# A change to a kernel

A Trainium2 kernel in raw Bass. Each change is traced through the code before it is run; then its result is given, and at the end why.

## The inputs

From the reference program:

~~~python
kernel_name = 'mk_macaron_d2_jaxref_r8_bc55f7'
~~~

The reference program's inputs, by name, type and shape:

~~~text
L0_attn_x: float32 [8, 512, 128]
L0_attn_Wq: float32 [1024, 128]
L0_attn_Wk: float32 [1024, 128]
L0_attn_Wv: float32 [1024, 128]
L0_attn_Wo: float32 [128, 1024]
L0_attn_bo: float32 [128]
L0_ffn_w_gate: float32 [352, 128]
L0_ffn_w_up: float32 [352, 128]
L0_ffn_w_down: float32 [128, 352]
L1_attn_w_qkv: float32 [6, 128, 384]
L1_attn_w_out: float32 [6, 128, 128]
L1_attn_b_out: float32 [6, 128]
L1_attn_gamma: float32 [6, 128]
L1_attn_beta: float32 [6, 128]
L1_ffn_Wg: float32 [8, 128]
L1_ffn_W1: float32 [8, 256, 128]
L1_ffn_W2: float32 [8, 256, 128]
L1_ffn_W3: float32 [8, 128, 256]
~~~

## The kernel

This version passes the check below. Parts that the changes do not touch are left out, as marked.

~~~python
from contextlib import ExitStack
import concourse.bass as bass
from concourse import mybir
F32 = mybir.dt.float32
I32 = mybir.dt.int32
F16 = mybir.dt.float16
ALU = mybir.AluOpType
ACT = mybir.ActivationFunctionType
AX = mybir.AxisListType
ds = bass.ds
P = 128
NB = 8
TPB = 4
SEQ = TPB * P
NT = NB * TPB
HEADS, DH = 16, 64
PAIRS = HEADS // 2
UPP = 2 * TPB
# ... lines 19 to 21 left out
E = 8
# ... lines 23 to 25 left out
NTILES = 2 * NT + 8
# ... lines 27 to 29 left out
SM_EPS = 1e-10
W_ATTN = 64.0
# ... lines 32 to 35 left out
class Chain:
    def __init__(self, eng, sem, base=0):
        self.eng, self.sem, self.base, self.n = eng, sem, base, 0
    def link(self, ins):
        self.n += 1
        ins.then_inc(self.sem, 1)
        self.eng.wait_ge(self.sem, self.base + self.n)
LN_LINKS = 15
FP4_LINKS = 8
def ln_stats(nc, ch, src, w, summed=False):
# ... lines 46 to 80 left out
        last = p.tensor_tensor(y, y, s, ALU.mult)
        ch.link(last)
def ln_apply(nc, src, dst, w, first=0):
    for t in range(src.shape[1]):
        c = slice(first + t, first + t + 1)
        last = nc.vector.tensor_scalar(dst[:, t, :], src[:, t, :], w["mean"][:, c], w["rstd"][:, c], ALU.subtract, ALU.mult)
# ... lines 87 to 97 left out
    ch.link(nc.vector.tensor_reduce(amax, blk(src), AX.X, ALU.max, apply_absolute_value=True))
# ... lines 99 to 109 left out
def ln_scratch(sb, tag, n=TPB):
    return {"stats": sb(f"{tag}_stats", [P, n, 6]), **{x: sb(f"{tag}_{x}", [P, n]) for x in ("mean", "gap", "var", "rstd", "tmp")}}
class Scope:
    def __init__(self, nc, ctx, tag):
        self.nc, self.ctx, self.tag, self.sems = nc, ctx, tag, []
    def sb(self, name, shape, dt=F32):
        return self.ctx.enter_context(self.nc.sbuf_tensor(f"{self.tag}_{name}", shape, dt))
    def bank(self, name, n=1):
        shape = [P, 512] if n == 1 else [P, n, 512]
        return self.ctx.enter_context(self.nc.psum_tensor(f"{self.tag}_{name}", shape, F32))
    def sem(self, name):
        self.sems.append(self.ctx.enter_context(self.nc.semaphore(f"{self.tag}_{name}")))
        return self.sems[-1]
def clear_spent(sp, mem):
    for sem in mem["spent"]:
        sp.sem_clear(sem)
def load_stage(nc, mem, dram):
    with ExitStack() as ctx:
# ... lines 128 to 136 left out
        zeroed, loaded, chain, q_done, dq_done, turned = (
            s.sem(n) for n in ("zeroed", "loaded", "chain", "q_done", "dq_done", "turned"))
        REST = INTER - 2 * P
        with nc.Block() as block:
            @block.sync
            def _(sp):
# ... lines 143 to 152 left out
                for i, name in enumerate(("wqT", "wkT", "wvT")):
                    sp.dma_start(mem["w_attn"][:, i, :], dram[name]).then_inc(mem["attn_w_loaded"], 16)
                sp.dma_start(mem["woT"][:], dram["woT"].rearrange("(g k) n -> k g n", k=P)).then_inc(mem["attn_w_loaded"], 16)
                sp.dma_start(mem["bo"][:], dram["bo"].to_broadcast([P, P])).then_inc(mem["attn_w_loaded"], 16)
            @block.scalar
            def _(act):
# ... lines 159 to 169 left out
                act.dma_start(mem["boutb"][:], dram["b_out"].to_broadcast([P, DEPTH, P])).then_inc(mem["l1_w_loaded"], 16)
# ... lines 171 to 175 left out
            def _(pool):
                ident = mem["ident"]
                nc.gpsimd.memset(ident[:], 0.0).then_inc(dq_done, 1)
# ... lines 179 to 204 left out
                        last = nc.tensor.transpose(banks[i][:, j * P:(j + 1) * P], src[:, j * P:(j + 1) * P], mem["ident"][:])
                    last.then_inc(turned, 1)
        mem["spent"] = s.sems
def ffn_stage(nc, mem, tag, splits=()):
    UT = 2
    UPG = 4
    GT = UT * UPG
    UNITS = NT // UT
    with ExitStack() as ctx:
# ... lines 214 to 229 left out
        (chain, xg_done, xq_done, x_turned, xqT_ready, gu_done, silu_done, h_done, hg_done, hq_done, h_turned,
         hqT_ready, down_done, added, padded, w_scaled, w_hi) = (s.sem(n) for n in (
# ... lines 232 to 234 left out
        HALF = GT * P // 2
        with nc.Block() as block:
# ... lines 237 to 240 left out
            def _(dve):
# ... lines 242 to 250 left out
                def add(n):
                    dve.wait_ge(down_done, n)
                    xt = mem["x"][:, (n - 1) * UT:n * UT, :]
                    nc.vector.scalar_tensor_tensor(out=xt, in0=down[:, 0:UT * P].rearrange("p (t d) -> p t d", d=P), scalar=0.5,
                                                   in1=xt, op0=ALU.mult, op1=ALU.add).then_inc(added, 1)
# ... lines 256 to 275 left out
            def _(pool):
# ... lines 277 to 284 left out
                for n in range(UNITS):
# ... lines 286 to 289 left out
                    nc.gpsimd.tensor_tensor(
# ... lines 291 to 293 left out
                        .to_broadcast([P, UT, INTER // BLK, BLK]), ALU.mult).then_inc(hq_done, 1)
                    if n % UPG == 0 and n + UPG < UNITS:
                        x_part(n // UPG + 1)
                    if n < len(splits):
                        src, hi, lo, scale = splits[n]
# ... lines 299 to 301 left out
            def _(act):
# ... lines 303 to 308 left out
                def x_out(g, k):
                    for j in range(2):
                        act.wait_ge(x_turned, 2 * g + j + 1)
                        nc.scalar.copy(xqT[k][:, j * HALF:(j + 1) * HALF], turn_x[:]).then_inc(xqT_ready, 1)
                x_out(0, 0)
                silu_gate(0)
                for n in range(UNITS):
# ... lines 316 to 323 left out
                    if n < len(splits):
                        src, hi, lo, scale = splits[n]
                        if n == 0:
                            act.wait_ge(mem["moe_w_loaded"], 16 * 4)
                        nc.scalar.mul(src, src, scale).then_inc(w_scaled, 1)
                        act.wait_ge(w_scaled, n + 1)
                        nc.scalar.copy(hi, src).then_inc(w_hi, 1)
                h_out(UNITS - 1)
            @block.tensor
            def _(pe):
# ... lines 334 to 339 left out
                def turn(g):
                    pe.wait_ge(xq_done, g + 1)
                    for j in range(2):
                        if j or g:
                            pe.wait_ge(xqT_ready, 2 * g + j)
                        for t in range(GT // 2):
                            c = j * HALF + t * P
                            last = nc.tensor.transpose(turn_x[:, t * P:(t + 1) * P], xq[:, c:c + P], mem["ident"][:])
                        last.then_inc(x_turned, 1)
                def way_down(n):
# ... lines 350 to 353 left out
                    for t in range(UT):
                        for j in range(3):
                            last = nc.tensor.transpose(turn_h[:, t, j * P:(j + 1) * P], hq[i][:, t, j * P:(j + 1) * P],
                                                       mem["ident"][:])
                    last.then_inc(h_turned, 1)
                    pe.wait_ge(hqT_ready, n + 1)
                    if n:
                        pe.wait_ge(added, n)
# ... lines 362 to 370 left out
                for n in range(UNITS):
                    g, v = divmod(n, UPG)
# ... lines 373 to 383 left out
def norm_stage(nc, mem, tag, splits, w_loaded):
    with ExitStack() as ctx:
# ... lines 386 to 389 left out
        chain, xn_done, t_done, x_hi, x_lo, w_scaled, w_hi = (
            s.sem(n) for n in ("chain", "xn_done", "t_done", "x_hi", "x_lo", "w_scaled", "w_hi"))
        xTb = [s.sb(f"xTb{i}", [P, SEQ]) for i in range(2)]
        with nc.Block() as block:
# ... lines 394 to 397 left out
            def _(dve):
                ch = Chain(dve, chain)
                ln_stats(nc, ch, mem["x"][:], lnw)
                for b in range(NB):
                    dve.wait_ge(t_done, b + 1)
                    ln_apply(nc, mem["x"][:, b * TPB:(b + 1) * TPB, :], xn[b % 2][:], lnw, b * TPB).then_inc(xn_done, 1)
            @block.scalar
            def _(act):
                def weights_high(splits, first):
                    for src, hi, lo, scale in splits:
                        nc.scalar.mul(src, src, scale).then_inc(w_scaled, 1)
                    for i, (src, hi, lo, scale) in enumerate(splits):
                        act.wait_ge(w_scaled, first + i + 1)
                        nc.scalar.copy(hi, src).then_inc(w_hi, 1)
                act.wait_ge(*w_loaded)
                weights_high(splits, 0)
                for b in range(NB):
                    cols = slice(b * SEQ, (b + 1) * SEQ)
                    act.wait_ge(t_done, b + 3)
                    act.wait_ge(x_lo, b + 1)
                    nc.scalar.copy(xTb[b % 2][:], turned[b % 2][:])
                    nc.scalar.copy(mem["xT"][:, 0, cols], turned[b % 2][:]).then_inc(x_hi, 1)
            @block.gpsimd
            def _(pool):
                def weights_low(splits, first):
                    for i, (src, hi, lo, scale) in enumerate(splits):
                        pool.wait_ge(w_hi, first + i + 1)
                        nc.gpsimd.tensor_tensor(lo, src, hi, ALU.subtract)
                weights_low(splits, 0)
                nc.gpsimd.sem_inc(x_lo, 2)
                for b in range(NB):
                    cols = slice(b * SEQ, (b + 1) * SEQ)
                    pool.wait_ge(x_hi, b + 3)
                    nc.gpsimd.tensor_tensor(mem["xT"][:, 1, cols], xTb[b % 2][:], mem["xT"][:, 0, cols], ALU.subtract)\
                      .then_inc(x_lo, 1)
            @block.tensor
            def _(pe):
                nc.tensor.sem_inc(t_done, 2)
                nc.tensor.sem_inc(x_hi, 2)
                for b in range(NB):
                    pe.wait_ge(xn_done, b + 1)
                    pe.wait_ge(x_hi, b + 1)
                    for t in range(TPB):
                        last = nc.tensor.transpose(turned[b % 2][:, t * P:(t + 1) * P], xn[b % 2][:, t, :], mem["ident"][:])
                    last.then_inc(t_done, 1)
        mem["spent"] = s.sems
def attn_stage(nc, mem, tag):
    with ExitStack() as ctx:
        s = Scope(nc, ctx, tag)
# ... lines 447 to 528 stand in the diff
                for g in range(PAIRS_ALL):
                    for head in range(2):
                        if g >= 2:
                            pool.wait_ge(sums_done, g - 1)
                        acc = psum[g % 2][:, head, :]
                        pool.wait_ge(exp_done, 8 * g + 4 * head + 2)
                        nc.gpsimd.tensor_tensor(acc, pT[g % 2][:, head, 0, :], pT[g % 2][:, head, 1, :], ALU.add).then_inc(chain, 1)
                        links += 1
                        pool.wait_ge(chain, links)
                        pool.wait_ge(exp_done, 8 * g + 4 * head + 3)
                        nc.gpsimd.tensor_tensor(acc, acc, pT[g % 2][:, head, 2, :], ALU.add).then_inc(chain, 1)
                        links += 1
                        pool.wait_ge(chain, links)
                        pool.wait_ge(exp_done, 8 * g + 4 * head + 4)
                        nc.gpsimd.tensor_tensor(acc, acc, pT[g % 2][:, head, 3, :], ALU.add).then_inc(added, 1)
                    if g % PAIRS == 3:
                        xt = mem["x"][:, g // PAIRS * TPB:(g // PAIRS + 1) * TPB, :]
                        nc.gpsimd.tensor_tensor(xt, xt, mem["bo"][:].unsqueeze(1).to_broadcast([P, TPB, P]), ALU.add)\
# ... lines 547 to 636 stand in the diff
                    if i == 0 and g >= 2:
                        act.wait_ge(pv_done, g - 1)
                        act.wait_ge(added, 2 * (g - 1))
                    nc.scalar.activation(pT[g % 2][:, head, kt, :], turned[i % 2][:], ACT.Exp).then_inc(exp_done, 1)
# ... lines 641 to 696 stand in the diff
                    nc.tensor.matmul(turned[i % 2][:], kh[k][:, head, tile], both[k][:, 0, head, :], start=True, stop=False)
                    nc.tensor.matmul(turned[i % 2][:], kl[k][:, head, tile], both[k][:, 1, head, :], start=False, stop=True)\
                      .then_inc(t_done, 1)
                def project(g, which):
                    b, pair = divmod(g, PAIRS)
# ... lines 702 to 737 stand in the diff
                    if pair == 0 and g:
# ... lines 739 to 769 stand in the diff
    CT = CB * TPB
    CHUNKS = NB // CB
    RING = 3
    YS = 4
    DESTS = 5
    GROUPS = NTILES // TPB
    PAIRS_ALL = NTILES // 2
    with ExitStack() as ctx:
        s = Scope(nc, ctx, tag)
        lnw = ln_scratch(s.sb, "ln", NT)
        if summed:
            lnw["stats"] = mem["x_stats"]
        rows = mem["rows"]
        xTb = [s.sb(f"xTb{i}", [P, SEQ]) for i in range(2)]
        wide = [P, CT, E]
        logits = s.sb("logits", [P, NT, E])
        rest, key, is1, is2, at1, at2 = (s.sb(n, wide) for n in ("rest", "key", "is1", "is2", "at1", "at2"))
        place = s.sb("place", wide)
        chosen = [s.sb(f"chosen{i}", wide, F16) for i in range(2)]
        v1, v2, k1, ex, p1 = (s.sb(n, [P, CT]) for n in ("v1", "v2", "k1", "ex", "p1"))
        before = s.sb("before", [P, CHUNKS + 1, E], F16)
        here = s.sb("here", [P, E])
        slot, slot_f = s.sb("slot", [P, 2, NT], I32), s.sb("slot_f", [P, 2, CT])
        earlier, ones = s.sb("earlier", [P, P], F16), s.sb("ones", [P, P], F16)
        step_i, step = s.sb("step_i", [P, E + NTILES], I32), s.sb("step", [P, E + NTILES])
        pad = s.sb("pad", [P, ROW])
        count_i = s.sb("count_i", [1, E], I32)
        need, start = s.sb("need", [1, 2 * E]), [s.sb(f"start{i}", [1, 2 * E]) for i in range(2)]
        reach, first = s.sb("reach", [1, NTILES, E]), s.sb("first", [1, NTILES, E])
        of, since, cap = s.sb("of", [1, NTILES]), s.sb("since", [1, NTILES]), s.sb("cap", [1, 1])
        tile_expert, tile_row = s.sb("tile_expert", [1, NTILES], I32), s.sb("tile_row", [1, NTILES], I32)
        xin = [s.sb(f"xin{i}", [P, TPB, ROW]) for i in range(RING)]
        x16 = [s.sb(f"x16_{i}", [P, 2, SEQ], F16) for i in range(2)]
        silu = [s.sb(f"silu{i}", [P, EH]) for i in range(3)]
        g = [s.sb(f"g{i}", [P, EH]) for i in range(4)]
        g16 = [s.sb(f"g16_{i}", [P, 2, 2 * EH], F16) for i in range(4)]
# ... lines 806 to 812 left out
        turned, count_bank, logit_bank, rank_bank, total = h[0:2], h[2], gt, y, h[0:2]
        (chain, consts, pool_chain, xn_done, t_done, x_out, l_done, l_out, copied, gap_done, ex_done, sel_done, rank_done, slot_done,
         summed_up, counted, count_out, padded, scattered) = (s.sem(n) for n in (
             "chain", "consts", "pool_chain", "xn_done", "t_done", "x_out", "l_done", "l_out", "copied", "gap_done", "ex_done",
             "sel_done", "rank_done", "slot_done", "summed_up", "counted", "count_out", "padded", "scattered"))
        x_turned, x_hi, x_lo, hid_done, silu_done, g_done, g_turned, g_hi, g_lo, y_done, y_half, y_out, dest_done, added, both = (
            s.sem(n) for n in ("x_turned", "x_hi", "x_lo", "hid_done", "silu_done", "g_done", "g_turned", "g_hi", "g_lo",
                               "y_done", "y_half", "y_out", "dest_done", "added", "both"))
        x_in = [s.sem(f"x_in{i}") for i in range(RING)]
        scat = [s.sem(f"scat{i}") for i in range(YS)]
        y_loaded = [s.sem(f"y_loaded{b}") for b in range(NB)]
# ... lines 824 to 826 left out
        live = lambda q: 0 <= q < PAIRS_ALL
        parts = lambda q: y[q % 2][:].rearrange("p (t a d) -> p t a d", t=2, a=2)
        with nc.Block() as block:
            @block.sync
            def _(sp):
# ... lines 832 to 845 left out
                for n in range(GROUPS):
                    if n >= RING:
                        sp.wait_ge(g_done, TPB * (n - RING + 1))
                        sp.wait_ge(x_turned, n - RING + 1)
                        sp.wait_ge(dest_done, n - RING + 1)
                    found = ahead.pop(0)
                    for t in range(TPB):
                        sp.dma_start(xin[n % RING][:, t, :], dram_rows[ds(found[t], P), :]).then_inc(x_in[n % RING], 16)
                    if n + 2 < GROUPS:
                        ahead.append(rows_of(n + 2))
                for i in range(YS):
                    sp.wait_ge(scat[i], 32 * (PAIRS_ALL // YS))
                by_token = dram_y.rearrange("(k b t p) d -> p b k t d", k=2, b=NB, t=TPB)
                for b in range(NB):
                    for k in range(2):
                        sp.dma_start(rows[k][:, tiles(b), 0:P], by_token[:, b, k, :, :]).then_inc(y_loaded[b], 16)
                if out is None:
                    return
                for b in range(NB):
                    sp.wait_ge(added, b + 1)
                    sp.dma_start(out[:, tiles(b), :], mem["x"][:, tiles(b), :]).then_inc(mem["stored"], 16)
            @block.gpsimd
            def _(pool):
                nc.gpsimd.memset(earlier[:], 1.0)
                nc.gpsimd.memset(ones[:], 1.0)
# ... lines 871 to 875 left out
                for k in range(2):
                    nc.gpsimd.memset(rows[k][:, :, P:ROW], 0.0)
# ... lines 878 to 883 left out
                for k in range(2):
                    nc.gpsimd.iota(rows[k].bitcast(I32)[:, :, P:P + 1], pattern=[[P, NT], [1, 1]], base=DUMP + k * NT * P,
# ... lines 886 to 888 left out
                for c in range(CHUNKS):
                    pool.wait_ge(slot_done, c + 1)
                    pool.wait_ge(copied, CB * (c + 1))
                    for t in range(c * CT, (c + 1) * CT):
                        for k in range(2):
                            nc.gpsimd.indirect_dma_start(dram_rows, bass.IndirectOffsetOnAxis(slot[:, k, t:t + 1], 0), rows[k][:, t, :],
# ... lines 895 to 902 left out
            def _(dve):
# ... lines 904 to 914 left out
                def gate(c):
# ... lines 916 to 920 left out
                    v.tensor_tensor(v2[:], v2[:], v1[:], ALU.subtract).then_inc(gap_done, 1)
# ... lines 922 to 938 left out
                def norm(c):
                    part = {n: a[:, chunk(c)] for n, a in lnw.items()}
# ... lines 941 to 946 left out
                def x_low(n):
                    dve.wait_ge(x_hi, n + 1)
                    nc.vector.tensor_tensor(x16[n % 2][:, 1, :], xb[:], x16[n % 2][:, 0, :], ALU.subtract).then_inc(x_lo, 1)
                def dests(n):
                    dve.wait_ge(x_in[n % RING], 16 * TPB * (n // RING + 1))
# ... lines 952 to 960 left out
                def g_low(q):
                    dve.wait_ge(g_hi, q + 1)
                    nc.vector.tensor_tensor(g16[q % 4][:, 1, :], gt[q % 2][:], g16[q % 4][:, 0, :], ALU.subtract).then_inc(g_lo, 1)
# ... lines 964 to 1012 left out
                for b in range(NB):
                    xt = mem["x"][:, tiles(b), :]
                    dve.wait_ge(both, b + 1)
                    v.scalar_tensor_tensor(out=xt, in0=total[b % 2][:].rearrange("p (t d) -> p t d", d=P), scalar=0.5 / W_MOE ** 2, in1=xt,
                                           op0=ALU.mult, op1=ALU.add).then_inc(added, 1)
                    if sums:
                        dve.wait_ge(added, b + 1)
# ... lines 1020 to 1022 left out
            def _(act):
                for b in range(NB + 1):
                    if b < NB:
                        act.wait_ge(xn_done, b + 1)
                        nc.scalar.copy(rows[1][:, tiles(b), 0:P], rows[0][:, tiles(b), 0:P]).then_inc(copied, 1)
                        act.wait_ge(t_done, b + 1)
# ... lines 1029 to 1043 left out
                def silu_of(j):
                    act.wait_ge(hid_done, j + 1)
                    nc.scalar.activation(silu[j % 3][:], h[j % 3][:, 0:EH], ACT.Silu, scale=1.0 / W_MOE).then_inc(silu_done, 1)
# ... lines 1047 to 1066 left out
            def _(pe):
# ... lines 1068 to 1087 left out
                for b in range(NB + 1):
                    if b < NB:
# ... lines 1090 to 1093 left out
                            last = nc.tensor.transpose(turned[b % 2][:, t * P:(t + 1) * P], rows[0][:, b * TPB + t, 0:P], mem["ident"][:])
                        last.then_inc(t_done, 1)
# ... lines 1096 to 1108 left out
                nc.tensor.matmul(count_bank[:, 0:E], ones[:], before[:, CHUNKS, :], start=True, stop=True).then_inc(counted, 1)
                def turn_x(n):
                    pe.wait_ge(x_in[n % RING], 16 * TPB * (n // RING + 1))
# ... lines 1112 to 1114 left out
                        last = nc.tensor.transpose(xb[:, t * P:(t + 1) * P], xin[n % RING][:, t, 0:P], mem["ident"][:])
# ... lines 1116 to 1174 left out
                for b in range(NB):
                    pe.wait_ge(y_loaded[b], 32)
                    if b >= 2:
                        pe.wait_ge(added, b - 1)
                    whole = total[b % 2][:].rearrange("p (t d) -> p t d", d=P)
                    for k in range(2):
                        last = nc.tensor.matmul(whole, mem["ident"][:], rows[k][:, tiles(b), 0:P], start=(k == 0), stop=(k == 1))
                    last.then_inc(both, 1)
        mem["spent"] = s.sems
def linear_attn_stage(nc, mem, tag):
    with ExitStack() as ctx:
# ... lines 1186 to 1200 left out
        (chain, xn_done, th_done, hT_done, q_done, k_done, qmax_done, kmax_done, eq_done, ek_done, inv_done, et_done,
         eqT_done, m_done, ms_done, g_done, gs_done, f_done, fs_done, o_done, y_done, biased, stats_done, pool_chain,
         rstd_done) = (s_.sem(n) for n in (
# ... lines 1204 to 1206 left out
        live = lambda s: 0 <= s < STEPS
# ... lines 1208 to 1210 left out
        with nc.Block() as block:
# ... lines 1212 to 1215 left out
            def _(dve):
                ch = Chain(dve, chain)
                ln_stats(nc, ch, mem["x"][:], lnw_x, summed=True)
                def pair_stats(s):
                    pair = slice(batch(s).start, batch(s + 1).stop)
# ... lines 1221 to 1234 left out
                for s in SLOTS:
# ... lines 1236 to 1245 left out
                    if live(s):
                        dve.wait_ge(k_done, s + 1)
                        nc.vector.tensor_reduce(kmax[:, s % 4, :], kb[:].rearrange("p (t c) -> p t c", c=P), AX.X, ALU.max,
                                                negate=True).then_inc(kmax_done, 1)
# ... lines 1250 to 1285 left out
            def _(act):
                act.wait_ge(mem["l1_w_loaded"], 16 * 6)
                for s in SLOTS:
# ... lines 1289 to 1291 left out
                    if live(s + 1):
                        l = (s + 1) // NB
                        act.wait_ge(th_done, s + 2)
                        nc.scalar.activation(hT[(s + 1) % 6][:], th[:], ACT.Identity, bias=mem["betaT"][:, l:l + 1],
                                             scale=mem["gammaT"][:, l:l + 1]).then_inc(hT_done, 1)
# ... lines 1297 to 1331 left out
                            last = nc.tensor.transpose(th[:, tiles[t]], xn[(s + 1) % 4][:, t, :], mem["ident"][:])
# ... lines 1333 to 1351 left out
                            last = nc.tensor.transpose(etb[:, tiles[t]], eq[(s - 1) % 2][:, tiles[t]], mem["ident"][:])
# ... lines 1353 to 1380 left out
def macaron_kernel(nc, dram, out, stages):
    with ExitStack() as ctx:
# ... lines 1383 to 1385 left out
        mem = {
            "x": s.sb("x", [P, NT, P]), "ident": s.sb("ident", [P, P]),
            "rank": s.sb("rank", [P, E]), "x_stats": s.sb("x_stats", [P, NT, 6]),
            "wguT": s.sb("wguT", [P, 2 * INTER]), "wdT": s.sb("wdT", [P, INTER_PAD]),
            "woT": s.sb("woT", [P, PAIRS, P]), "bo": s.sb("bo", [P, P]),
            "w12T": s.sb("w12T", [P, E, 2 * EH]), "w12_16": s.sb("w12_16", [P, 2, E, 2 * EH], F16),
# ... lines 1392 to 1406 left out
        w_attn, w_attn16, w12, w12_16 = (mem[n] for n in ("w_attn", "w_attn16", "w12T", "w12_16"))
# ... lines 1408 to 1448 left out
~~~

## The check

Each version is built for the chip and then run in the instruction-level simulator with its race detector on. The run must end, and the outputs must be finite and agree with the reference within bounds. A version can fail by a data race, a semaphore race, a deadlock, NaN or inf, wrong values, a read of memory that it has not written, or a refusal by the build. The simulator fills memory that was never written with NaN and refuses most reads of bytes that still belong to an earlier tile.

## Change 1, to the kernel above

~~~diff
--- before.py
+++ after.py
@@ -447,82 +447,81 @@
         PAIRS_ALL = NB * PAIRS
         RING = 3
         M_UNIT = 64.0
+        HALF = SEQ // 2
+        QUAD = P // 4
         both = [s.sb(f"both{i}", [P, 2, 2, SEQ], F16) for i in range(RING)]
         kh = [s.sb(f"kh{i}", [P, 2, SEQ], F16) for i in range(RING)]
         kl = [s.sb(f"kl{i}", [P, 2, SEQ], F16) for i in range(RING)]
-        part = [s.sb(f"part_{n}", [P, 2, SEQ], F16) for n in "qk"]
-        vv = [s.sb(f"v{i}", [P, TPB, P]) for i in range(4)]
+        head_of = [[s.sb(f"high_{n}{i}", [P, SEQ], F16) for i in range(2)] for n in "qk"]
+        rest_of = [s.sb(f"low_{n}", [P, SEQ], F16) for n in "qk"]
+        vv = [s.sb(f"v{i}", [P, TPB, P]) for i in range(2)]
         pT = [s.sb(f"pT{i}", [P, 2, TPB, SEQ]) for i in range(2)]
         psum = [mem["w_attn"][:, i, :].rearrange("p (h q) -> p h q", h=2) for i in range(2)]
-        total, rinv = mem["w_attn"][:, 2, 0:SEQ], mem["w_attn"][:, 2, SEQ:2 * SEQ]
-        nmax = [s.sb(f"nmax{i}", [P, P]) for i in range(2)]
-        mrow = [s.sb(f"mrow{i}", [TPB, P], F16) for i in range(2)]
-        oT = [s.sb(f"oT{i}", [P, SEQ]) for i in range(2)]
-        ones = mem["spare"][:, 0:DH]
+        total, packed, rinv = mem["w_attn"][:, 2, 0:HALF], mem["w_attn"][:, 2, HALF:SEQ], mem["w_attn"][:, 2, SEQ:2 * SEQ]
+        nmax = s.sb("nmax", [P, UPP])
+        mrow = s.sb("mrow", [UPP, P], F16)
+        oT = s.sb("oT", [P, SEQ])
+        ones = mem["spare"][:, 0:QUAD]
         score = [s.bank(f"score{i}") for i in range(2)]
         turned = [s.bank(f"turned{i}") for i in range(2)]
         pv, sums, proj, out = (s.bank(n) for n in ("pv", "sums", "proj", "out"))
-        (set_up, proj_done, hi_done, lo_done, v_out, s_done, s_read, t_done, exp_done, chain, added, sums_done, total_done,
-         rinv_done, pv_done, o_done, out_done, biased, x_added) = (s.sem(n) for n in (
-             "set_up", "proj_done", "hi_done", "lo_done", "v_out", "s_done", "s_read", "t_done", "exp_done", "chain",
-             "added", "sums_done", "total_done", "rinv_done", "pv_done", "o_done", "out_done", "biased", "x_added"))
-        s_in = [s.sem(f"s_in{i}") for i in range(RING)]
-        t_in = [s.sem(f"t_in{i}") for i in range(RING)]
-        m_in = [s.sem(f"m_in{i}") for i in range(2)]
-        S_DMAS, T_DMAS = 8, 2
+        max_bank = sums[0:UPP, HALF:HALF + P]
+        (set_up, qk_done, v_done, hi_done, lo_done, v_out, s_done, s_read, m_done, m_out, m_in, t_done, exp_done, chain, added,
+         sums_done, total_done, packed_done, rinv_in, pv_done, o_done, out_done, biased, x_added) = (s.sem(n) for n in (
+             "set_up", "qk_done", "v_done", "hi_done", "lo_done", "v_out", "s_done", "s_read", "m_done", "m_out", "m_in", "t_done",
+             "exp_done", "chain", "added", "sums_done", "total_done", "packed_done", "rinv_in", "pv_done", "o_done", "out_done",
+             "biased", "x_added"))
+        q_in = [s.sem(f"q_in{i}") for i in range(RING)]
+        k_in = [s.sem(f"k_in{i}") for i in range(RING)]
+        Q_DMAS, K_DMAS, R_DMAS = 4, 6, 4
         halves = (slice(0, DH), slice(DH, P))
         live = lambda g: 0 <= g < PAIRS_ALL
         PERIODS = range(-2, PAIRS_ALL + 2)
-        def bank_use(g, j):
-            if g < 0:
-                return j if j < 2 else j - 1
-            if g == PAIRS_ALL - 1:
-                return 9 + 10 * g
-            return 9 + 10 * g + j
-        UNIT_USE = (0, 1, 3, 4, 6, 7, 8, 9)
-        TURN_USE = (5, 2)
-        score_use = lambda g, i: bank_use(g - 1, UNIT_USE[i])
-        turn_use = lambda g, head: bank_use(g - 1 + head, TURN_USE[head])
         with nc.Block() as block:
             @block.sync
             def _(sp):
                 clear_spent(sp, mem)
-                def to_rows(g, which, part_i):
-                    src = part[which]
+                def q_rows(g):
                     k = g % RING
+                    sp.wait_ge(hi_done, 2 * g + 1)
                     for head in range(2):
-                        rows = src[halves[head], part_i, :]
-                        if which == 0 and part_i == 0:
-                            sp.dma_start(both[k][0:DH, :, head, :], rows.unsqueeze(1).to_broadcast([DH, 2, SEQ])).then_inc(s_in[k], 16)
-                        elif which == 0:
-                            sp.dma_start(both[k][DH:P, 0, head, :], rows).then_inc(s_in[k], 16)
-                        elif part_i == 0:
-                            sp.dma_start(kh[k][0:DH, head, :], rows).then_inc(s_in[k], 16)
-                            sp.dma_start(kh[k][DH:P, head, :], rows).then_inc(s_in[k], 16)
-                        else:
-                            sp.dma_start(kl[k][0:DH, head, :], rows).then_inc(t_in[k], 16)
-                def max_row(g, head):
-                    sp.wait_ge(s_read, turn_use(g, head) + 1)
-                    sp.dma_start(both[g % RING][DH:DH + 1, 1, head, :].rearrange("o (t q) -> o t q", q=P), mrow[head][:])\
-                      .then_inc(m_in[head], 16)
-                sp.wait_ge(set_up, RING + 3)
+                        sp.dma_start(both[k][0:DH, :, head, :],
+                                     head_of[0][g % 2][halves[head], :].unsqueeze(1).to_broadcast([DH, 2, SEQ])).then_inc(q_in[k], 16)
+                    sp.wait_ge(lo_done, 2 * g + 1)
+                    for head in range(2):
+                        sp.dma_start(both[k][DH:P, 0, head, :], rest_of[0][halves[head], :]).then_inc(q_in[k], 16)
+                def k_rows(g):
+                    k = g % RING
+                    sp.wait_ge(hi_done, 2 * g + 2)
+                    for head in range(2):
+                        for half in halves:
+                            sp.dma_start(kh[k][half, head, :], head_of[1][g % 2][halves[head], :]).then_inc(k_in[k], 16)
+                    sp.wait_ge(lo_done, 2 * g + 2)
+                    for head in range(2):
+                        sp.dma_start(kl[k][0:DH, head, :], rest_of[1][halves[head], :]).then_inc(k_in[k], 16)
+                def max_row(g):
+                    sp.wait_ge(m_out, g + 1)
+                    sp.dma_start(both[g % RING][DH:DH + 1, 1, :, :].rearrange("o h (t q) -> o (h t) q", q=P), mrow[:]).then_inc(m_in, 16)
+                def spread(g):
+                    sp.wait_ge(packed_done, g + 1)
+                    if g:
+                        sp.wait_ge(o_done, g)
+                    for head in range(2):
+                        for half in range(2):
+                            first = (2 * head + half) * QUAD
+                            sp.dma_start(rinv[halves[head], half * HALF:(half + 1) * HALF],
+                                         packed[first:first + 1, :].unsqueeze(1).to_broadcast([1, DH, HALF])).then_inc(rinv_in, 16)
+                sp.wait_ge(set_up, RING + 2)
                 for g in PERIODS:
-                    if live(g):
-                        max_row(g, 1)
                     if live(g + 2):
                         if g + 2 >= RING:
                             sp.wait_ge(t_done, 8 * (g + 3 - RING))
-                        sp.wait_ge(hi_done, 2 * (g + 2) + 1)
-                        to_rows(g + 2, 0, 0)
-                        sp.wait_ge(lo_done, 2 * (g + 2) + 1)
-                        to_rows(g + 2, 0, 1)
+                        q_rows(g + 2)
+                        k_rows(g + 2)
                     if live(g + 1):
-                        max_row(g + 1, 0)
-                    if live(g + 2):
-                        sp.wait_ge(hi_done, 2 * (g + 2) + 2)
-                        to_rows(g + 2, 1, 0)
-                        sp.wait_ge(lo_done, 2 * (g + 2) + 2)
-                        to_rows(g + 2, 1, 1)
+                        max_row(g + 1)
+                    if live(g - 1):
+                        spread(g - 1)
             @block.gpsimd
             def _(pool):
                 links = 0
@@ -547,90 +546,83 @@
                           .then_inc(biased, 1)
             @block.vector
             def _(dve):
-                def neg_max(g, i):
-                    head, qt = divmod(i, TPB)
-                    use = score_use(g, i)
-                    dve.wait_ge(s_done, use + 1)
-                    nc.vector.tensor_reduce(nmax[head][:, qt:qt + 1], score[use % 2][:], AX.X, ALU.max, negate=True)\
-                      .then_inc(s_read, 1)
-                def max_row(g, head):
-                    use = turn_use(g, head)
-                    dve.wait_ge(s_done, use + 1)
+                def neg_max(g, qt):
+                    if qt == 0 and g:
+                        dve.wait_ge(m_done, g)
+                    for head in range(2):
+                        dve.wait_ge(s_done, 8 * g + 2 * qt + head + 1)
+                        nc.vector.tensor_reduce(nmax[:, head * TPB + qt:head * TPB + qt + 1], score[head][:], AX.X, ALU.max, negate=True)\
+                          .then_inc(s_read, 1)
+                def max_row(g):
+                    dve.wait_ge(m_done, g + 1)
                     if g:
-                        dve.wait_ge(m_in[head], 16 * g)
-                    nc.vector.tensor_scalar(mrow[head][:], score[use % 2][0:TPB, 0:P], 1.0 / M_UNIT, None, ALU.mult)\
-                      .then_inc(s_read, 1)
+                        dve.wait_ge(m_in, 16 * g)
+                    nc.vector.tensor_scalar(mrow[:], max_bank, 1.0 / M_UNIT, None, ALU.mult).then_inc(m_out, 1)
                 def low(g, which):
                     dve.wait_ge(hi_done, 2 * g + 1 + which)
                     scale = (DH ** -0.5 / W_ATTN, 1.0 / W_ATTN)[which]
-                    pair = part[which]
-                    nc.vector.scalar_tensor_tensor(out=pair[:, 1, :], in0=proj[:], scalar=scale, in1=pair[:, 0, :], op0=ALU.mult,
-                                                   op1=ALU.subtract).then_inc(lo_done, 1)
-                def inv_total(g):
+                    nc.vector.scalar_tensor_tensor(out=rest_of[which][:], in0=proj[:], scalar=scale, in1=head_of[which][g % 2][:],
+                                                   op0=ALU.mult, op1=ALU.subtract).then_inc(lo_done, 1)
+                def invert(g):
                     dve.wait_ge(total_done, g + 1)
-                    nc.vector.reciprocal(rinv, total).then_inc(rinv_done, 1)
+                    if g:
+                        dve.wait_ge(rinv_in, 16 * R_DMAS * g)
+                    nc.vector.reciprocal(packed, total).then_inc(packed_done, 1)
                 def normalise(g):
                     dve.wait_ge(pv_done, g + 1)
-                    dve.wait_ge(rinv_done, g + 1)
-                    if g >= 2:
-                        dve.wait_ge(out_done, g - 1)
-                    nc.vector.tensor_tensor(oT[g % 2][:], pv[:], rinv, ALU.mult).then_inc(o_done, 1)
+                    dve.wait_ge(rinv_in, 16 * R_DMAS * (g + 1))
+                    if g:
+                        dve.wait_ge(out_done, g)
+                    nc.vector.tensor_tensor(oT[:], pv[:], rinv, ALU.mult).then_inc(o_done, 1)
                 def add_x(b):
                     dve.wait_ge(out_done, (b + 1) * PAIRS)
                     dve.wait_ge(biased, b + 1)
                     xt = mem["x"][:, b * TPB:(b + 1) * TPB, :]
                     nc.vector.tensor_tensor(xt, out[:].rearrange("p (t d) -> p t d", d=P), xt, ALU.add).then_inc(x_added, 1)
-                nc.vector.memset(nmax[0][:], 0.0)
-                nc.vector.memset(nmax[1][:], 0.0).then_inc(set_up, 1)
                 for i in range(RING):
                     nc.vector.memset(both[i][DH:P, 1, :, :], 0.0)
                     nc.vector.memset(kl[i][DH:P, :, :], 0.0).then_inc(set_up, 1)
                 nc.vector.memset(ones[:], 1.0).then_inc(set_up, 1)
-                dve.wait_ge(set_up, RING + 2)
+                dve.wait_ge(set_up, RING + 1)
                 for i in range(RING):
                     last = nc.vector.memset(kl[i][DH:DH + 1, :, :], M_UNIT)
                 last.then_inc(set_up, 1)
                 for g in PERIODS:
                     if live(g + 1):
                         neg_max(g + 1, 0)
+                    if live(g - 2):
+                        normalise(g - 2)
+                    if live(g + 1):
                         neg_max(g + 1, 1)
-                    if live(g):
-                        max_row(g, 1)
+                    if live(g + 2):
+                        low(g + 2, 0)
                     if live(g + 1):
                         neg_max(g + 1, 2)
                         neg_max(g + 1, 3)
                     if live(g + 2):
-                        low(g + 2, 0)
+                        low(g + 2, 1)
                     if live(g + 1):
-                        max_row(g + 1, 0)
-                    if live(g + 2):
-                        low(g + 2, 1)
+                        max_row(g + 1)
                     if live(g - 1):
-                        inv_total(g - 1)
-                    if live(g + 1):
-                        neg_max(g + 1, 4)
-                        neg_max(g + 1, 5)
-                    if live(g - 1):
-                        normalise(g - 1)
-                    if live(g + 1):
-                        neg_max(g + 1, 6)
-                        neg_max(g + 1, 7)
+                        invert(g - 1)
                     if live(g - 2) and (g - 2) % PAIRS == PAIRS - 1:
                         add_x((g - 2) // PAIRS)
             @block.scalar
             def _(act):
                 def high(g, which):
-                    act.wait_ge(proj_done, 3 * g + 1 + which)
+                    act.wait_ge(qk_done, 2 * g + 1 + which)
                     if g:
-                        act.wait_ge(s_in[(g - 1) % RING], 16 * S_DMAS * ((g - 1) // RING + 1))
-                        act.wait_ge(t_in[(g - 1) % RING], 16 * T_DMAS * ((g - 1) // RING + 1))
+                        act.wait_ge(q_in[(g - 1) % RING], 16 * Q_DMAS * ((g - 1) // RING + 1))
+                        act.wait_ge(k_in[(g - 1) % RING], 16 * K_DMAS * ((g - 1) // RING + 1))
+                    if g >= 2:
+                        act.wait_ge(s_done, 8 * (g - 1))
                     scale = (DH ** -0.5 / W_ATTN, 1.0 / W_ATTN)[which]
-                    nc.scalar.mul(part[which][:, 0, :], proj[:], scale).then_inc(hi_done, 1)
+                    nc.scalar.mul(head_of[which][g % 2][:], proj[:], scale).then_inc(hi_done, 1)
                 def values_in(g):
-                    act.wait_ge(proj_done, 3 * g + 3)
-                    if g >= 4:
-                        act.wait_ge(pv_done, g - 3)
-                    nc.scalar.mul(vv[g % 4][:].rearrange("p t d -> p (t d)"), proj[:], 1.0 / W_ATTN).then_inc(v_out, 1)
+                    act.wait_ge(v_done, g + 1)
+                    if g >= 2:
+                        act.wait_ge(pv_done, g - 1)
+                    nc.scalar.mul(vv[g % 2][:].rearrange("p t d -> p (t d)"), proj[:], 1.0 / W_ATTN).then_inc(v_out, 1)
                 def exp(g, i):
                     head, kt = divmod(i, TPB)
                     act.wait_ge(t_done, 8 * g + i + 1)
@@ -641,56 +633,53 @@
                 def total_out(g):
                     act.wait_ge(sums_done, g + 1)
                     if g:
-                        act.wait_ge(rinv_done, g)
-                    nc.scalar.activation(total, sums[:], ACT.Copy, bias=SM_EPS).then_inc(total_done, 1)
+                        act.wait_ge(packed_done, g)
+                    nc.scalar.activation(total, sums[:, 0:HALF], ACT.Copy, bias=SM_EPS).then_inc(total_done, 1)
                 for g in PERIODS:
                     if live(g):
                         exp(g, 0)
                         exp(g, 1)
-                        exp(g, 2)
                     if live(g + 2):
                         high(g + 2, 0)
                     if live(g):
-                        exp(g, 3)
+                        for i in range(2, 6):
+                            exp(g, i)
                     if live(g + 2):
                         high(g + 2, 1)
+                    if live(g):
+                        exp(g, 6)
+                        exp(g, 7)
                     if live(g - 1):
                         total_out(g - 1)
                     if live(g):
-                        for i in range(4, 7):
-                            exp(g, i)
-                    if live(g + 2):
-                        values_in(g + 2)
-                    if live(g):
-                        exp(g, 7)
+                        values_in(g)
             @block.tensor
             def _(pe):
                 XY = [(0, 0), (0, 1), (1, 0)]
-                def bank_free(use):
-                    if use >= 2:
-                        pe.wait_ge(s_read, use - 1)
-                def scores(g, i):
-                    head, qt = divmod(i, TPB)
-                    use = score_use(g, i)
-                    k = g % RING
-                    if i == 0:
-                        pe.wait_ge(s_in[k], 16 * S_DMAS * (g // RING + 1))
-                    bank_free(use)
-                    nc.tensor.matmul(score[use % 2][:], both[k][:, 0, head, qt * P:(qt + 1) * P], kh[k][:, head, :], start=True,
-                                     stop=True).then_inc(s_done, 1)
-                def max_turned(g, head):
-                    use = turn_use(g, head)
-                    pe.wait_ge(s_read, score_use(g, head * TPB + TPB - 1) + 1)
-                    bank_free(use)
-                    nc.tensor.transpose(score[use % 2][:, 0:P], nmax[head][:], mem["ident"][:]).then_inc(s_done, 1)
+                def scores(g, qt):
+                    if qt == 0:
+                        pe.wait_ge(hi_done, 2 * g + 2)
+                    if g or qt:
+                        pe.wait_ge(s_read, 8 * g + 2 * qt)
+                    for head in range(2):
+                        rows = halves[head]
+                        nc.tensor.matmul(score[head][:], head_of[0][g % 2][rows, qt * P:(qt + 1) * P], head_of[1][g % 2][rows, :],
+                                         start=True, stop=True).then_inc(s_done, 1)
+                def max_turned(g):
+                    pe.wait_ge(s_read, 8 * (g + 1))
+                    if g:
+                        pe.wait_ge(m_out, g)
+                    if g >= 2:
+                        pe.wait_ge(total_done, g - 1)
+                    nc.tensor.transpose(max_bank, nmax[:], mem["ident"][:]).then_inc(m_done, 1)
                 def scores_turned(g, i):
                     head, kt = divmod(i, TPB)
                     k = g % RING
                     tile = slice(kt * P, (kt + 1) * P)
                     if i == 0:
-                        pe.wait_ge(t_in[k], 16 * T_DMAS * (g // RING + 1))
-                    if kt == 0:
-                        pe.wait_ge(m_in[head], 16 * (g + 1))
+                        pe.wait_ge(q_in[k], 16 * Q_DMAS * (g // RING + 1))
+                        pe.wait_ge(k_in[k], 16 * K_DMAS * (g // RING + 1))
+                        pe.wait_ge(m_in, 16 * (g + 1))
                     n = 8 * g + i
                     if n >= 2:
                         pe.wait_ge(exp_done, n - 1)
@@ -702,36 +691,48 @@
                     cols = slice(pair * P, (pair + 1) * P)
                     w = mem["w_attn16"][:, which]
                     x = lambda part_i, first, n: mem["xT"][:, part_i, b * SEQ + first:b * SEQ + first + n]
-                    if which == 0 and g:
-                        pe.wait_ge(v_out, g)
+                    if which == 0:
+                        if g >= 3:
+                            pe.wait_ge(v_out, g - 2)
+                        if g:
+                            pe.wait_ge(lo_done, 2 * g)
                     elif which == 1:
                         pe.wait_ge(lo_done, 2 * g + 1)
-                    elif which == 2:
-                        pe.wait_ge(lo_done, 2 * g + 2)
+                    else:
+                        pe.wait_ge(lo_done, 2 * min(g + 3, PAIRS_ALL))
+                        if g:
+                            pe.wait_ge(v_out, g)
                     if which < 2:
                         for i, (w_part, x_part) in enumerate(XY):
                             last = nc.tensor.matmul(proj[:], w[:, w_part, cols], x(x_part, 0, SEQ), start=(i == 0), stop=(i == 2))
+                        last.then_inc(qk_done, 1)
                     else:
                         for t in range(TPB):
                             for i, (x_part, w_part) in enumerate(XY):
                                 last = nc.tensor.matmul(proj[:, t * P:(t + 1) * P], x(x_part, t * P, P), w[:, w_part, cols],
                                                         start=(i == 0), stop=(i == 2))
-                    last.then_inc(proj_done, 1)
-                def values(g):
+                        last.then_inc(v_done, 1)
+                def add_up(g):
                     pe.wait_ge(added, 2 * (g + 1))
                     if g:
                         pe.wait_ge(total_done, g)
+                    pe.wait_ge(m_out, min(g + 2, PAIRS_ALL))
                     for head in range(2):
-                        last = nc.tensor.matmul(sums[halves[head], :], ones[:], psum[g % 2][:, head, :], start=True, stop=True)
+                        for half in range(2):
+                            first = (2 * head + half) * QUAD
+                            last = nc.tensor.matmul(sums[first:first + QUAD, 0:HALF], ones[:],
+                                                    psum[g % 2][:, head, half * HALF:(half + 1) * HALF], start=True, stop=True)
                     last.then_inc(sums_done, 1)
-                    pe.wait_ge(v_out, g + 1)
-                    if g:
-                        pe.wait_ge(o_done, g)
-                    for kt in range(TPB):
-                        for head in range(2):
-                            last = nc.tensor.matmul(pv[halves[head], :], vv[g % 4][:, kt, halves[head]], pT[g % 2][:, head, kt, :],
-                                                    start=(kt == 0), stop=(kt == TPB - 1))
-                    last.then_inc(pv_done, 1)
+                def values(g, kt):
+                    if kt == 0:
+                        pe.wait_ge(v_out, g + 1)
+                        if g:
+                            pe.wait_ge(o_done, g)
+                    for head in range(2):
+                        last = nc.tensor.matmul(pv[halves[head], :], vv[g % 2][:, kt, halves[head]], pT[g % 2][:, head, kt, :],
+                                                start=(kt == 0), stop=(kt == TPB - 1))
+                    if kt == TPB - 1:
+                        last.then_inc(pv_done, 1)
                 def output(g):
                     pair = g % PAIRS
                     pe.wait_ge(o_done, g + 1)
@@ -739,31 +740,34 @@
                         pe.wait_ge(x_added, g // PAIRS)
                     for t in range(TPB):
                         tile = slice(t * P, (t + 1) * P)
-                        last = nc.tensor.matmul(out[:, tile], oT[g % 2][:, tile], mem["woT"][:, pair, :],
+                        last = nc.tensor.matmul(out[:, tile], oT[:, tile], mem["woT"][:, pair, :],
                                                 start=(pair == 0 and t == 0), stop=(pair == PAIRS - 1), skip_group_check=True)
                     last.then_inc(out_done, 1)
-                pe.wait_ge(set_up, RING + 3)
+                pe.wait_ge(set_up, RING + 2)
                 for g in PERIODS:
                     for i in range(UPP):
-                        if live(g + 1):
-                            scores(g + 1, i)
                         if live(g):
                             scores_turned(g, i)
-                        if i == 1 and live(g):
-                            max_turned(g, 1)
-                        if i == 2 and live(g + 2):
+                        if i % 2 == 0 and live(g + 1):
+                            scores(g + 1, i // 2)
+                        if i == 1 and live(g + 2):
                             project(g + 2, 0)
-                        if i == 3:
-                            if live(g - 2):
-                                output(g - 2)
-                            if live(g + 2):
-                                project(g + 2, 1)
-                            if live(g + 1):
-                                max_turned(g + 1, 0)
-                            if live(g - 1):
-                                values(g - 1)
-                        if i == 6 and live(g + 2):
-                            project(g + 2, 2)
+                        if i == 3 and live(g - 2):
+                            output(g - 2)
+                        if i == 5 and live(g + 2):
+                            project(g + 2, 1)
+                    if live(g - 1):
+                        add_up(g - 1)
+                        values(g - 1, 0)
+                    if live(g + 1):
+                        max_turned(g + 1)
+                    if live(g - 1):
+                        values(g - 1, 1)
+                    if live(g):
+                        project(g, 2)
+                    if live(g - 1):
+                        values(g - 1, 2)
+                        values(g - 1, 3)
         mem["spent"] = s.sems
 def expert_stage(nc, mem, tag, out=None, summed=False, sums=False):
     CB = 2
~~~

### Trace

1. Hunks in order.
- Setup: `both`, `kh`, `kl` are kept. `part` becomes `head_of` (2 slots for each of q, k) and `rest_of`. `vv` goes from 4 slots to 2. `nmax` is [128,8], `mrow` [8,128] F16, `oT` single. `total`, `packed` and `rinv` lie in `w_attn[:,2]`. `max_bank` shares the `sums` bank. The semaphores are renamed.
- SP: `q_rows`, `k_rows`, `max_row`, `spread`.
- DVE: maxima by qt for both heads, `max_row`, `low`, `invert`, `normalise`; `set_up` totals change.
- ACT: `high` gains an `s_done` wait; `values_in` moves to period g; `total_out` reads half a bank.
- PE: scores from `head_of`, `max_turned`, `project` waits, `add_up` in quadrants, `values` split by kt, new period order.

2. Names and space. The tuple has 24 names and 24 strings in the same order. `head_of` takes 4096 B and `rest_of` 2048 B against 4096 B for `part`. `vv` saves 4096 B and `oT` 2048 B, so SBUF use falls. PSUM stays at 8 banks. Semaphores go from 27 to 30, while the expert stage lists 49.

3. `set_up`. DVE increments 3 in the loop and 1 for `ones` = 4 = `RING + 1`, then 1 = 5 = `RING + 2`, which SP and PE await. `nmax` lost its memset; are bytes read unwritten? Its 8 columns are `head*TPB+qt`, all written before `s_read` reaches 8(g+1), which `max_turned` awaits.

4. Values. The score is q_high·k_high with K=64 on rows `halves[head]` of both operands, one bank per head. Its max is only the shift subtracted before exp; dropping q_low changes it slightly and the softmax cancels it. The transpose of [128,8] gives [8,128] in `sums[0:8,256:384]`, inside the bank. DMA target `(h t) q` matches row order head*4+qt. The row holds -max/64 and `kl` row 64 holds 64. `kh` has k_high in both halves and `both[:,0]` has q_high, q_low, so the product is as before.

5. Totals. `sums[first:first+32, 0:256]`, first = 0, 32, 64, 96 for (head, half) = (0,0), (0,1), (1,0), (1,1): legal quadrant starts, 32 rows from `ones` [128,32]. `spread` copies one row to `rinv[halves[head], half*256:...]`, the matching head and columns. A source [1,64,256] against a [64,256] target has equal element order; the old `mrow` DMA also paired 2-D with 3-D. The partition step is in dim 0 on both sides.

6. Ring of `head_of`. `high(g)` overwrites slot g%2. Readers: scores(g-2), closed by `s_done` 8(g-1); row DMAs of g-2, awaited by ACT at `high(g-1)`; `low(g-2)`, through `qk_done`, whose project waited `lo_done` 2g. `rest_of` is rewritten by `low(g)` after `hi_done`, itself behind the full `q_in`/`k_in` of g-1.

7. `q_in` and `k_in` thresholds. Per g: 2+2 = 4 and 4+2 = 6 DMAs. Slot k is reused by g+3 after `t_done` 8(g+1), whose scores_turned awaited the full counts, so no increments mix. `max_row(g)` follows `q_rows(g)` on SP, so row 64 of `both` is free too.

8. `proj` bank. PE order in period g: project(g+2,0), project(g+2,1), project(g,2). For G=3, period 1: `v_out` ≥ 1 covers V of pair 0, `lo_done` ≥ 6 covers K of pair 2. V of g=0 waits `lo_done` 6, given by low(2,1) in the same period. g=62 and 63: `min` gives 128, the total of lows.

9. Shared `sums` bank: can PE write while ACT or DVE reads, or ACT and DVE read together? PE order: max_turned(G+1), add_up(G), max_turned(G+2). add_up(G) waits `m_out` G+2, so max_row(G+1) has read; and `total_done` G. max_turned(G+2) waits `total_done` G+1, so total_out(G) has read, and `m_out` G+2. The two readers are separated by the PE write between them. G=63: `m_out` min(65,64)=64. G=0: `m_out` 2, from max_row(1) in period 0. `start=True` clears written bits of the bank in its quadrants, as the Trainium skill's PSUM page says, but nothing accumulates across calls here.

10. `total`/`packed`/`rinv`. total_out(g) waits `packed_done` g; invert(g) waits `rinv_in` 64g; spread(g) waits `o_done` g; normalise(g) waits 64(g+1). A DMA semaphore is sound only at its full count (DMA page of the Trainium skill); spread(g+1) cannot start before invert(g+1), which waited 64(g+1). `m_in` is guarded alike by max_row.

11. `oT`, `pv`, `vv`. normalise(g) waits `out_done` g. values(g,0) waits `o_done` g. values_in(g) waits `pv_done` g-1, so values(g-2) is over. The `pv` group spans project and transpose, which use other banks; heads lie in different quadrants.

12. Deadlock, periods -2 and -1. PE projects 0; high and low(0) follow; SP sends rows. Period -1: scores(0,0); project(1,0) needs `lo_done` 2. scores(0,1) needs `s_read` 2. project(1,1) needs low(1,0), behind neg_max(0,1), whose scores were issued at i=2. max_turned(0) needs `s_read` 8.

13. Middle period g. scores_turned(g,0) needs max_row(g) from SP's previous period. DVE normalise(g-2) needs spread(g-2), also previous. output(g-2) at i=3 needs it, behind scores(g+1,0) at i=0. project(g+2,1) at i=5 needs low(g+2,0), thus high(g+2,0) after exp(g,1); fine. At the end add_up(g-1) needs Pool's sums of g-1; max_turned(g+1) needs total_out(g-1), behind exp 7 and high(g+2,1), all issued earlier on PE. project(g,2) needs low(g+2,1), which DVE reaches before max_row(g+1). No cycle.

14. Last periods. Period 64: add_up(63), values(63), total_out(63), invert(63), spread(63). Period 65: normalise(63), output(63), add_x(7) with `out_done` 64. output(8) in period 10 waits `x_added` 1, from add_x(0) at the end of DVE period 9.

15. Unseen: semaphore allocation across stages. Nothing printed there clashes.

16. Weighing: no fault was found. The riskiest access is the `sums` bank shared by `max_bank`; `pe.wait_ge(m_out, min(g + 2, PAIRS_ALL))` and `pe.wait_ge(total_done, g - 1)` close it. The forecast is a pass.

Verdict before the run: it passes the check (chance of passing: 88 in 100).

### Result

The version passed the check. It also gave the right result on a Trainium2 chip.

## Why change 1 passed

A near version failed with a data race:

~~~text
PsumBankConflict: PSUM bank conflict (core 0): PE WRITE(at_sums) and the earlier Activation READ(at_sums) both use PSUM bank 5, partitions 0-31, and nothing orders them: the earlier instruction is Activation instruction #101 and engine PE is only synchronized with Activation instructions through #97.
Prior Instruction I-6310 : ACT Activation wait:S[at_sums_done]>=1 out=[dt.float32@m_rows1_set+2048:[[6144, 128], [1, 256]]] in=[dt.float32@at_sums_set:[[512, 128], [1, 256]], 0.0000000001, 1, 0] func=ActivationFunctionType.Copy  update:S[at_total_done]++1
[cut]
~~~

From that version to this one:

~~~diff
--- before.py
+++ after.py
@@ -670,4 +670,6 @@
                     if g:
                         pe.wait_ge(m_out, g)
+                    if g >= 2:
+                        pe.wait_ge(total_done, g - 1)
                     nc.tensor.transpose(max_bank, nmax[:], mem["ident"][:]).then_inc(m_done, 1)
                 def scores_turned(g, i):
@@ -715,4 +717,5 @@
                     if g:
                         pe.wait_ge(total_done, g)
+                    pe.wait_ge(m_out, min(g + 2, PAIRS_ALL))
                     for head in range(2):
                         for half in range(2):
~~~

The weak place is the PSUM bank of `sums`, which `max_bank` now shares. `add_up` and `max_turned` write it on PE, ACT reads it in `total_out`, and DVE reads it in `max_row`. PE reaches `add_up(G)` and then `max_turned(G+2)` in the same period, so the transpose could start while `total_out(G)` still reads.

The near version lacks `if g >= 2: pe.wait_ge(total_done, g - 1)`. Its message names a PE write and Activation #101, a read that waits for `at_sums_done` >= 1 and increments `at_total_done`: this is `total_out(0)`. The PE write is likely `max_turned(2)`. The transpose writes 8 partitions, in line with partitions 0-31, and `add_up(1)` already waits for `total_done` 1. With the line, `max_turned(2)` waits for 1 too.

The second added line, `pe.wait_ge(m_out, min(g + 2, PAIRS_ALL))`, orders `add_up(G)` after the DVE read in `max_row(G+1)`. No run shows that pair failing.

The rule comes from the message, and the Trainium skill's page on PSUM agrees: two engines must not use one bank and quadrant at once. Other columns of the bank do not help. The two readers are kept apart by the PE write between them.

The trace in hindsight. The forecast was right. Step 9 decided it: it asked whether PE could write the shared bank under a reader and found both waits, with G=0 and G=63 counted correctly. Recounted: 24 names, 30 semaphores against 27, `set_up` 4 then 5, 64 per pair on `rinv_in`, `lo_done` 6 for the first V projection and 128 at the end. Step 15 rested on unseen semaphore allocation across stages; the simulator pass settles it for the simulator, and the separate chip run gave the right result. Step 4's judgement that dropping q_low from the maximum is harmless is settled within the check's bounds.

To carry over. When a change places a second, small result in a PSUM bank and quadrant that already hold another, check that each PE write of either result there waits for the last reader of the other on every engine, even where the columns differ.
